# A change to a kernel

A Trainium2 kernel in raw Bass. Each change is traced through the code before it is run; then its result is given, and at the end why.

## The inputs

From the reference program:

~~~python
kernel_name = 'mk_vit_tower_postln_d1_tok_img1024_r4_483d73'
~~~

The reference program's inputs, by name, type and shape:

~~~text
x: float32 [32, 3, 64, 64]
L0_tok_W: float32 [256, 768]
L0_tok_b: float32 [256]
L0_tok_pos_emb: float32 [16, 256]
L0_attn_Wg: float32 [256, 1]
L0_attn_bg: float32 [1]
L0_attn_Wq: float32 [256, 256]
L0_attn_Wk: float32 [256, 16]
L0_attn_Wv: float32 [256, 16]
L0_attn_Wo: float32 [256, 256]
L0_attn_A: float32 [256, 256]
L0_attn_Wb: float32 [256, 256]
L0_attn_Wc: float32 [256, 256]
L0_attn_Dp: float32 [256]
L0_attn_W1: float32 [256, 1024]
L0_attn_b1: float32 [1024]
L0_attn_W2: float32 [1024, 256]
L0_attn_b2: float32 [256]
L0_attn_ln1_w: float32 [256]
L0_attn_ln1_b: float32 [256]
L0_attn_ln2_w: float32 [256]
L0_attn_ln2_b: float32 [256]
L0_attn_skip_gate: float32 [1]
L0_ffn_weight: float32 [256, 256]
~~~

## The kernel

This version passes the check below. Parts that the changes do not touch are left out, as marked.

~~~python
from contextlib import ExitStack
import numpy as np
import concourse.bass as bass
from concourse import mybir
F32 = mybir.dt.float32
F32R = mybir.dt.float32r
ALU = mybir.AluOpType
ACT = mybir.ActivationFunctionType
AX = mybir.AxisListType
P = 128
B = 32
NP = 4
T = NP * NP
PS = 16
CH = 3
D = 256
C = D // P
H = 16
HD = D // H
HPC = P // HD
R = B * T
NT = R // P
TPT = T // NT
KT = CH * PS * PS // P
F = 4 * D
FJ = F // P
TOPK = T // 4
EPS = 1e-5
ROUND = 1.5 * 2.0 ** 23
QMAX, QMIN = 7.0, -8.0
V_HEAD = HPC - 32 // HD
# ... lines 32 to 38 left out
    earlier = (np.arange(T)[None, :] < np.arange(T)[:, None]).astype(np.float32).reshape(1, T * T)
# ... lines 40 to 45 left out
def vit_block(nc, x, tok_W, tok_b, tok_pos, Wg, bg, Wq, Wk, Wv, Wo, A, Wb, Wc, Dp, W1, b1, W2, b2,
              ln1_w, ln1_b, ln2_w, ln2_b, skip_gate, ffn_w, consts, row_sel, out):
    with ExitStack() as ctx:
        def sb(name, shape, dt=F32):
            return ctx.enter_context(nc.sbuf_tensor(name, shape, dt))
        def sem(name):
            return ctx.enter_context(nc.semaphore(name))
# ... lines 53 to 60 left out
        earlier = cst[:, o:o + T * T]
        hadamard = cst[:, o + T * T:]
        a_in = sb("a_in", [P, C, D])
        AT = sb("AT", [P, C, D])
        def carve(tensor, *shapes):
            at, views = 0, []
            for shape in shapes:
                size = int(np.prod(shape))
                names = " ".join("abcd"[:len(shape)])
                views.append(tensor[:, at:at + size].rearrange(f"p ({names}) -> p {names}",
                                                               **dict(zip("abcd", shape))))
                at += size
            return views
# ... lines 74 to 83 left out
        def halves(name, chunks, cols):
            return sb(name + "_hi", [P, chunks, cols], F32R), sb(name + "_lo", [P, chunks, cols], F32R)
        proj_r = sb("proj_r", [P, (FJ + FJ // 2) * D], F32R)
        wb_hi, wb_lo, wq_hi, wq_lo, wkv_hi, wkv_lo = carve(proj_r, *[(C, D)] * 4, *[(C, P)] * 2)
        g2_hi, g2_lo_a = carve(proj_r, (FJ, D), (FJ // 2, D))
        wc_hi, wc_lo = halves("wc", C, D)
# ... lines 90 to 96 left out
        def hidden(p, part, j):
            if p == 0:
                return (g_hi, g_lo)[part][:, j]
            if part == 0:
                return g2_hi[:, j]
            return g2_lo_a[:, j] if j < FJ // 2 else g2_lo_b[:, j - FJ // 2]
# ... lines 103 to 175 left out
        bank = [ctx.enter_context(nc.psum_tensor(f"bank{i}", [P, 512], F32)) for i in range(8)]
        def by_head(w):
            return w.rearrange("p k (h d) -> p k h d", h=HPC)
        def scan_bank(m, par):
            return bank[2 * m + par]
# ... lines 181 to 190 left out
        tok_done, h_ready, var1, rstd1 = sem("tok_done"), sem("h_ready"), sem("var1"), sem("rstd1")
        xhat_ready, xhat_T, xn_c0, xn_c1, xn_split = (
            sem("xhat_ready"), sem("xhat_T"), sem("xn_c0"), sem("xn_c1"), sem("xn_split"))
        wb_split, wkv_split, wq_split, wco_split = sem("wb_split"), sem("wkv_split"), sem("wq_split"), sem("wco_split")
        had_ready, w1_hi_ready, w1_lo_ready, w2_hi_ready, w2_lo_ready = (
# ... lines 196 to 199 left out
        state_m0, state_m1, hid_split = sem("state_m0"), sem("state_m1"), sem("hid_split")
        kv_done, krep_ready, kblk_ready = sem("kv_done"), sem("krep_ready"), sem("kblk_ready")
        vT_ready, vsd_done, vsd_ready = sem("vT_ready"), sem("vsd_done"), sem("vsd_ready")
        vblk_act, vblk_dve, o_rows_done, o_rows_ready = sem("vblk_act"), sem("vblk_dve"), sem("o_rows_done"), sem("o_rows_ready")
# ... lines 204 to 208 left out
        y_done, x2_ready, base2_ready, var2, rstd2 = sem("y_done"), sem("x2_ready"), sem("base2_ready"), sem("var2"), sem("rstd2")
        x2hat_ready, x2hat_T, xn2_c0, xn2_c1, xn2_split = (
            sem("x2hat_ready"), sem("x2hat_T"), sem("xn2_c0"), sem("xn2_c1"), sem("xn2_split"))
        up_done, gelu_done, g_even, g_odd, down_done = (
            sem("up_done"), sem("gelu_done"), sem("g_even"), sem("g_odd"), sem("down_done"))
        tail_rows_ready, var3, rstd3, shift3, h2_ready, h2_T, h2T_hi_s, h2T_lo_s = (
            sem("tail_rows_ready"), sem("var3"), sem("rstd3"), sem("shift3"), sem("h2_ready"), sem("h2_T"), sem("h2T_hi_s"), sem("h2T_lo_s"))
        had_done, quant_ready, quant_T, quantT_ready = sem("had_done"), sem("quant_ready"), sem("quant_T"), sem("quantT_ready")
        wsc_ready, posb_hi_ready, posb_split = sem("wsc_ready"), sem("posb_hi_ready"), sem("posb_split")
        tern_ready, tern_T, ternT_hi_s, ternT_split = sem("tern_ready"), sem("tern_T"), sem("ternT_hi_s"), sem("ternT_split")
        fin_done, var4, rstd4, out_ready, last_out_ready = (
            sem("fin_done"), sem("var4"), sem("rstd4"), sem("out_ready"), sem("last_out_ready"))
        dve_done = sem("dve_done")
        pool_done = sem("pool_done")
        block = ctx.enter_context(nc.Block())
        units = [(c, part) for c in range(CH) for part in ("w", 0, 1)]
        def unit_bank(u):
            return bank[4 + u % 4]
        def pair_cols(p):
            return slice(p * 2 * P, (p + 1) * 2 * P)
        def tile_cols(t):
            return slice(t * P, (t + 1) * P)
        down_bank = [bank[7], bank[4], bank[5], bank[6]]
        def norm1_bank(p, c):
            return bank[(6, 4)[p] + c]
        def norm2_bank(p, c):
            return bank[6] if c == 0 else (bank[7], bank[5])[p]
        def group_patches(engine, c, part):
            half = PS // 2
            src = x_in[:, c].rearrange("p (r j q) -> p j r q", r=PS, j=NP)[:, :, part * half:(part + 1) * half]
            dst = x_by_patch[:, c, part].rearrange("p j (r q) -> p j r q", r=half)
            return (engine.copy if engine is nc.scalar else engine.tensor_copy)(dst, src)
        @block.sync
        def _(sp):
            for c in range(CH):
                if c == 0:
                    sp.dma_start(cst[:, 0:P], consts[:, 0:P]).then_inc(ld_ident, 16)
                sp.dma_start(w_in[:, c], tok_W.rearrange("(a p) (c f) -> p c a f", p=P, c=CH)[:, c]).then_inc(ld_w[c], 16)
                sp.dma_start(x_in[:, c], x.rearrange("b c (i r) w -> c b i (r w)", i=NP)[c]).then_inc(ld_x[c], 16)
            sp.dma_start(fw_in[:], ffn_w.rearrange("(a p) n -> p a n", p=P)).then_inc(ld_fw, 16)
            sp.dma_start(a_in[:], A.rearrange("(a p) n -> p a n", p=P)).then_inc(ld_a, 16)
            sp.dma_start(wb_in[:], Wb.rearrange("(a p) n -> p a n", p=P)).then_inc(ld_wb, 16)
            for dst, src in ((ln1w, ln1_w), (ln1b, ln1_b), (ln2w, ln2_w), (ln2b, ln2_b)):
                sp.dma_start(dst[:], src.rearrange("(a p) -> p a", p=P), allow_slow_non_contiguous=True).then_inc(ld_ln, 16)
            sp.dma_start(wk_in[:], Wk.rearrange("(a p) n -> p a n", p=P)).then_inc(ld_wkv, 16)
            sp.dma_start(wv_in[:], Wv.rearrange("(a p) n -> p a n", p=P)).then_inc(ld_wkv, 16)
            sp.dma_start(wq_in[:], Wq.rearrange("(a p) n -> p a n", p=P)).then_inc(ld_wq, 16)
            sp.dma_start(cst[:, P:], consts[:, P:]).then_inc(ld_cst, 16)
            sp.dma_start(bg_col[:], bg.partition_broadcast(P)).then_inc(ld_gates, 16)
            sp.dma_start(sg_col[:], skip_gate.partition_broadcast(P)).then_inc(ld_gates, 16)
            sp.dma_start(wg_row[:], Wg.rearrange("d a -> (d a)").partition_broadcast(P)).then_inc(ld_gates, 16)
            for dst, src in ((dp_row, Dp), (l1w_row, ln1_w), (l1b_row, ln1_b), (b2_row, b2)):
                sp.dma_start(dst[:], src.partition_broadcast(P)).then_inc(ld_rows, 16)
            sp.dma_start(wc_in[:], Wc.rearrange("(a p) n -> p a n", p=P)).then_inc(ld_wc, 16)
            sp.dma_start(wo_in[:], Wo.rearrange("(a p) n -> p a n", p=P)).then_inc(ld_wo, 16)
            sp.wait_ge(unit_T, len(units))
            sp.dma_start(w1_in[:], W1.rearrange("(a p) n -> p a n", p=P)).then_inc(ld_w1, 16)
            sp.dma_start(b1c[:], b1.rearrange("(a p) -> p a", p=P), allow_slow_non_contiguous=True).then_inc(ld_w1, 16)
            sp.dma_start(w2_in[:], W2.rearrange("(a p) n -> p a n", p=P)).then_inc(ld_w2, 16)
            for t in range(NT):
                if t < NT - 1:
                    sp.wait_ge(out_ready, t + 1)
                else:
                    sp.wait_ge(last_out_ready, 1)
                sp.dma_start(out[:, TPT * t:TPT * (t + 1), :].rearrange("b k d -> k b d"), o_rows[:, t]).then_inc(stored, 16)
            sp.wait_ge(stored, 16 * NT)
        @block.tensor
        def _(pe):
            def tr(dst, src, identity=None):
                return nc.tensor.transpose(dst, src, ident if identity is None else identity)
            def product(dst, lhs, rhs, first=True, last=True, check=False, parts=((0, 0), (1, 0), (0, 1))):
                passes = [(i, a, b) for a, b in parts for i in range(len(lhs))
                          if lhs[i][a] is not None and rhs[i][b] is not None]
                for n, (i, a, b) in enumerate(passes):
                    ins = nc.tensor.matmul(dst, lhs[i][a], rhs[i][b], start=first and n == 0,
                                           stop=last and n == len(passes) - 1, skip_group_check=check)
                return ins
            rhs_hi_part, rhs_lo_part = ((0, 0), (1, 0)), ((0, 1),)
            def unit_transposes(u):
                c, part = units[u]
                if u >= 4:
                    pe.wait_ge(unit_lo, u - 3)
                dst = unit_bank(u)
                if part == "w":
                    pe.wait_ge(ld_w[c], 16)
                    for hf in range(2):
                        for a in range(C):
                            k = hf * C + a
                            ins = tr(dst[:, k * P:(k + 1) * P], w_in[:, c, a, hf * P:(hf + 1) * P])
                else:
                    if part == 0:
                        pe.wait_ge(x_grouped_dve, c + 1)
                    elif c == 0:
                        pe.wait_ge(x_grouped_act, 1)
                    else:
                        pe.wait_ge(x_grouped_pool, c)
                    for j in range(NP):
                        ins = tr(dst[:, j * P:(j + 1) * P], x_by_patch[:, c, part, j])
                ins.then_inc(unit_T, 1)
            def patch_product(k, p):
                c, part = k // 2, k % 2
                pe.wait_ge(unit_lo, 3 * c + part + 2)
                for t in (2 * p, 2 * p + 1):
                    ins = product(bank[t][:, 0:D], [(xT_hi[:, k, tile_cols(t)], xT_lo[:, k, tile_cols(t)])],
                                  [(tokWT_hi[:, k], tokWT_lo[:, k])], first=(k == 0), last=(k == KT - 1))
                    if k == KT - 1:
                        ins.then_inc(tok_done, 1)
            pe.wait_ge(ld_ident, 16)
            for u in (0, 1, 2, 3):
                unit_transposes(u)
            def place_product(p):
                pe.wait_ge(posb_split, 1)
                for t in (2 * p, 2 * p + 1):
                    product(bank[t][:, 0:D], [(sel_hi[:, tile_cols(t)], None)], [(posb_hi, posb_lo)],
                            first=False, last=False)
            def norm1_transposes(p):
                if p == 0:
                    pe.wait_ge(unit_lo, 8)
                else:
                    pe.wait_ge(unit_lo, 9)
                    pe.wait_ge(a_ready, 1)
                for t in (2 * p, 2 * p + 1):
                    pe.wait_ge(xhat_ready, t + 1)
                    for c in range(C):
                        ins = tr(norm1_bank(p, c)[:, t % 2 * P:(t % 2 + 1) * P], xhat[:, t, c * P:(c + 1) * P])
                ins.then_inc(xhat_T, 1)
            patch_product(0, 0)
            unit_transposes(4)
            unit_transposes(5)
            patch_product(1, 0)
            unit_transposes(6)
            unit_transposes(7)
            unit_transposes(8)
            place_product(0)
            for k in range(2, KT):
                patch_product(k, 0)
            patch_product(0, 1)
            place_product(1)
            for k in range(1, KT - 2):
                patch_product(k, 1)
            pe.wait_ge(ld_a, 16)
            for k in range(C):
                for a in range(C):
                    ins = tr(bank[5][:, (2 * k + a) * P:(2 * k + a + 1) * P], a_in[:, a, k * P:(k + 1) * P])
            ins.then_inc(a_T, 1)
            norm1_transposes(0)
            for k in range(KT - 2, KT):
                patch_product(k, 1)
            def scan_inputs(p, par, parts, first, last):
                for m in range(C):
                    rhs = [tuple(v[:, k, pair_cols(p)].rearrange("q (u e b) -> q u e b", e=2, b=B)[:, :, par, :]
                                 for v in (xn_hi, xn_lo)) for k in range(C)]
                    lhs = [(wb_hi[:, k, m * P:(m + 1) * P], wb_lo[:, k, m * P:(m + 1) * P]) for k in range(C)]
                    ins = product(scan_bank(m, par)[:, p * P:(p + 1) * P], lhs, rhs, first=first, last=last, check=True,
                                  parts=parts)
                return ins
            xn_pairs = [(xn_hi[:, k], xn_lo[:, k]) for k in range(C)]
            def queries(m, p, done, parts=rhs_hi_part + rhs_lo_part):
                ins = product(bank[6 + m][:, pair_cols(p)], [(wq_hi[:, k, m * P:(m + 1) * P], wq_lo[:, k, m * P:(m + 1) * P])
                                                             for k in range(C)],
                              [(hi[:, pair_cols(p)], lo[:, pair_cols(p)]) for hi, lo in xn_pairs],
                              first=(parts[0] == (0, 0)), last=(parts[-1] == (0, 1)), parts=parts)
                if p == 1:
                    ins.then_inc(done, 1)
            pe.wait_ge(wq_split, 1)
            pe.wait_ge(xn_c0, 2)
            pe.wait_ge(xn_c1, 2)
            queries(0, 0, q0_done, rhs_hi_part)
            queries(1, 0, q1_done, rhs_hi_part)
            pe.wait_ge(wb_split, 1)
            pe.wait_ge(h_ready, NT)
            for par in range(2):
                scan_inputs(0, par, rhs_hi_part, True, False)
            pe.wait_ge(xn_split, 1)
            for par in range(2):
                scan_inputs(0, par, rhs_lo_part, False, False).then_inc(pre_done, 1)
            norm1_transposes(1)
            def scan_step(t):
                dst = [scan_bank(m, t % 2)[:, t // 2 * B:(t // 2 + 1) * B] for m in range(C)]
                for k, state in ((0, state_m0), (1, state_m1)):
                    pe.wait_ge(state, t)
                    for m in range(C):
                        ins = nc.tensor.matmul(dst[m], AT[:, k, m * P:(m + 1) * P], hid[:, k, (t - 1) * B:t * B],
                                               start=False, stop=(k == 1), skip_group_check=True)
                        if k == 1:
                            ins.then_inc((step_m0, step_m1)[m], 1)
            def scores(n):
                pe.wait_ge(q0_ready, 1)
                pe.wait_ge(q1_ready, 1)
                pe.wait_ge(kblk_ready, HPC)
                for b in range(16 * n, 16 * n + 16):
                    i, q = b % 16 // 4, b % 4
                    ins = nc.tensor.matmul(bank[6 + n][32 * q:32 * q + 32, i * P:(i + 1) * P],
                                           qT[:, b].rearrange("p c t -> p (c t)"),
                                           kblk[:, b].rearrange("p h s -> p (h s)"), start=True, stop=True)
                ins.then_inc(s_done, 1)
            scan_step(1)
            queries(0, 0, q0_done, rhs_lo_part)
            queries(1, 0, q1_done, rhs_lo_part)
            pe.wait_ge(wkv_split, 1)
            pe.wait_ge(xn_split, 2)
            product(bank[4][:, :], [(wkv_hi[:, k], wkv_lo[:, k]) for k in range(C)], xn_pairs).then_inc(kv_done, 1)
            scan_step(2)
            queries(0, 1, q0_done)
            scan_step(3)
            pe.wait_ge(vT_ready, 1)
            for t in range(NT):
                ins = tr(bank[5][:, t * HD:(t + 1) * HD], vT[:, t * P:(t + 1) * P], ident[0:HD, 0:HD])
            ins.then_inc(vm_T, 1)
            queries(1, 1, q1_done)
            scan_step(4)
            pe.wait_ge(krep_ready, 2)
            pe.wait_ge(vm_ready, 1)
            nc.tensor.matmul(bank[4][:, :], spread, v_masked.rearrange("p e t d -> p (e t d)"),
                             start=True, stop=True).then_inc(vsd_done, 1)
            scan_step(5)
            scores(0)
            scan_step(6)
            scores(1)
            scan_step(7)
            scan_inputs(1, 0, rhs_hi_part + rhs_lo_part, False, True)
            def probs_to_keys(n):
                pe.wait_ge(exp_done, n + 1)
                for i in range(4):
                    ins = tr(bank[6 + n][:, i * P:(i + 1) * P],
                             prob[:, n, i * 8:i * 8 + 8, :].rearrange("p h s -> p (h s)"))
                ins.then_inc(pT_done, 1)
            def attend(n):
                pe.wait_ge(pT_ready, n + 1)
                pe.wait_ge((vblk_act, vblk_dve)[n], HPC)
                for b in range(16 * n, 16 * n + 16):
                    i, q = b % 16 // 4, b % 4
                    ins = nc.tensor.matmul(bank[6 + n][32 * q:32 * q + 32, i * P:(i + 1) * P], pT[:, b * 32:(b + 1) * 32],
                                           vblk[n][:, b % 16].rearrange("p h d -> p (h d)"), start=True, stop=True)
                ins.then_inc(o_rows_done, 1)
            def heads_to_features(n):
                pe.wait_ge(o_rows_ready, n + 1)
                for i in range(4):
                    ins = tr(bank[6 + n][:, i * P:(i + 1) * P], head_rows[:, n, i * P:(i + 1) * P])
                ins.then_inc(o_done, 1)
            def mix_dst(t):
                return bank[4 + t // 2][:, (t % 2) * D:(t % 2 + 1) * D]
            def mix_states(t, last=False):
                if t < 2:
                    pe.wait_ge(vsd_ready, 1)
                else:
                    pe.wait_ge(vm_ready, 1)
                pe.wait_ge(hid_split, t + 1)
                pe.wait_ge(wco_split, 1)
                ins = product(mix_dst(t), [(hid_hi[:, k, tile_cols(t)], hid_lo[:, k, tile_cols(t)]) for k in range(C)],
                              [(wc_hi[:, k], wc_lo[:, k]) for k in range(C)], first=(t % 2 == 0), last=last, check=True)
                if last:
                    ins.then_inc(y_done, 1)
            def mix_heads(t, last=True):
                pe.wait_ge(wco_split, 2)
                pe.wait_ge(o_lo, 2)
                ins = product(mix_dst(t), [(oT_hi[:, k, tile_cols(t)], oT_lo[:, k, tile_cols(t)]) for k in range(C)],
                              [(wo_hi[:, k], wo_lo[:, k]) for k in range(C)], first=False, last=last, check=True)
                if last:
                    ins.then_inc(y_done, 1)
            probs_to_keys(0)
            scan_step(8)
            scan_inputs(1, 1, rhs_hi_part + rhs_lo_part, False, True)
            probs_to_keys(1)
            attend(0)
            scan_step(9)
            attend(1)
            mix_states(0)
            heads_to_features(0)
            scan_step(10)
            heads_to_features(1)
            mix_states(1)
            scan_step(11)
            mix_heads(0)
            mix_heads(1)
            scan_step(12)
            mix_states(2)
            mix_heads(2)
            scan_step(13)
            pe.wait_ge(tern_ready, 1)
            pe.wait_ge(x2_ready, 2)
            for k in range(C):
                for a in range(C):
                    ins = tr(bank[4][:, (2 * k + a) * P:(2 * k + a + 1) * P], tern[:, a, k * P:(k + 1) * P])
            ins.then_inc(tern_T, 1)
            scan_step(14)
            def norm2_transposes(p):
                pe.wait_ge(x2hat_ready, 2 * p + 2)
                if p == 0:
                    pe.wait_ge(o_lo, 2)
                else:
                    pe.wait_ge(x2_ready, NT)
                    pe.wait_ge(xn2_c0, 2)
                for t in range(2):
                    for c in range(C):
                        ins = tr(norm2_bank(p, c)[:, t * P:(t + 1) * P], x2hat[:, 2 * p + t, c * P:(c + 1) * P])
                ins.then_inc(x2hat_T, 1)
            def up(p, j, parts=rhs_hi_part + rhs_lo_part):
                n = p * FJ + j
                if parts[0] == (0, 0):
                    if n < 4:
                        pe.wait_ge((state_m0, state_m1)[j // 2], T - 1 + j % 2)
                        pe.wait_ge(w1_hi_ready, 2)
                        pe.wait_ge(w1_lo_ready, 1)
                    if n >= 4:
                        pe.wait_ge(gelu_done, n - 3)
                    if j == 0:
                        pe.wait_ge(xn2_c0, 2 * p + 1)
                        pe.wait_ge(xn2_c1, 2 * p + 1)
                if parts[-1] == (0, 1):
                    pe.wait_ge(xn2_split, p + 1)
                ins = product(bank[j % 4][:, (j // 4) * D:(j // 4 + 1) * D],
                              [(w1_hi[:, k, j * P:(j + 1) * P], w1_lo[:, k, j * P:(j + 1) * P]) for k in range(C)],
                              [(xn2_hi[:, p, k], xn2_lo[:, p, k]) for k in range(C)],
                              first=(parts[0] == (0, 0)), last=(parts[-1] == (0, 1)), parts=parts)
                if parts[-1] == (0, 1):
                    ins.then_inc(up_done, 1)
            def down(t, chunks=range(FJ)):
                p, i = t // 2, t % 2
                pe.wait_ge(w2_hi_ready, 4)
                pe.wait_ge(w2_lo_ready, 4)
                if t == 0:
                    pe.wait_ge(xn2_c1, 2)
                elif t == 1:
                    pe.wait_ge(ternT_split, 1)
                elif t == 2:
                    pe.wait_ge(xn2_c1, 4)
                else:
                    pe.wait_ge(xn2_c0, 4)
                for j in chunks:
                    pe.wait_ge((g_even, g_odd)[j % 2], p * FJ // 2 + j // 2 + 1)
                    ins = product(down_bank[t][:, 0:D], [tuple(hidden(p, part, j)[:, i * P:(i + 1) * P] for part in (0, 1))],
                                  [(w2_hi[:, j], w2_lo[:, j])], first=(j == 0), last=(j == FJ - 1))
                if chunks[-1] == FJ - 1:
                    ins.then_inc(down_done, 1)
            def tail_transposes(t):
                pe.wait_ge(tail_rows_ready, t + 1)
                for c in range(C):
                    ins = tr(down_bank[t][:, c * P:(c + 1) * P], tail_rows[:, t, c * P:(c + 1) * P])
                ins.then_inc(h2_T, 1)
            def rotate(t):
                pe.wait_ge(had_ready, 1)
                pe.wait_ge(h2T_lo_s, t + 1)
                product(down_bank[t][:, 0:D], [(h2T_hi[:, t, k], h2T_lo[:, t, k]) for k in range(C)],
                        [(had[:, k], None) for k in range(C)]).then_inc(had_done, 1)
            def quant_transposes(t):
                pe.wait_ge(quant_ready, t + 1)
                for c in range(C):
                    ins = tr(down_bank[t][:, c * P:(c + 1) * P], quant[:, t, c * P:(c + 1) * P])
                ins.then_inc(quant_T, 1)
            def ternary(t):
                pe.wait_ge(quantT_ready, t + 1)
                product(down_bank[t][:, 0:D], [(quantT[:, t, k], None) for k in range(C)],
                        [(ternT_hi[:, k], ternT_lo[:, k]) for k in range(C)]).then_inc(fin_done, 1)
            norm2_transposes(0)
            scan_step(15)
            mix_heads(3, last=False)
            for j in (0, 2, 1):
                up(0, j, rhs_hi_part)
            for j in (0, 1):
                up(0, j, rhs_lo_part)
            mix_states(3, last=True)
            up(0, 2, rhs_lo_part)
            up(0, 3)
            for j in range(4, FJ):
                up(0, j)
            down(0, range(0, 2))
            norm2_transposes(1)
            down(0, range(2, FJ))
            for part in (rhs_hi_part, rhs_lo_part):
                for j in (0, 1):
                    up(1, j, part)
            tail_transposes(0)
            down(1, range(0, 4))
            up(1, 2)
            down(1, range(4, FJ))
            up(1, 3)
            rotate(0)
            up(1, 4)
            tail_transposes(1)
            up(1, 5)
            up(1, 6)
            up(1, 7)
            quant_transposes(0)
            down(2, range(0, 2))
            rotate(1)
            down(2, range(2, 4))
            ternary(0)
            down(2, range(4, 6))
            down(2, range(6, FJ))
            quant_transposes(1)
            down(3, range(0, 2))
            tail_transposes(2)
            ternary(1)
            down(3, range(2, 4))
            rotate(2)
            down(3, range(4, FJ))
            tail_transposes(3)
            quant_transposes(2)
            rotate(3)
            ternary(2)
            quant_transposes(3)
            ternary(3)
        @block.scalar
        def _(act):
            def unit_views(u):
                c, part = units[u]
                if part == "w":
                    dst = [v[:, 2 * c:2 * c + 2].rearrange("p k n -> p (k n)") for v in (tokWT_hi, tokWT_lo)]
                    return unit_bank(u)[:, :], *dst
                src = unit_bank(u)[:, :].rearrange("p (j b i) -> p j i b", j=NP, i=NP)
                return src, *[v[:, 2 * c + part].rearrange("p (i j b) -> p j i b", i=NP, j=NP) for v in (xT_hi, xT_lo)]
# ... lines 621 to 630 left out
            def token_rows(t):
                act.wait_ge(tok_done, t + 1)
                nc.scalar.copy(h[:, t], bank[t][:, 0:D]).then_inc(h_ready, 1)
            def weights_hi(load, n, pairs, done):
                act.wait_ge(load, n)
                for dst, src in pairs:
                    ins = nc.scalar.copy(dst, src)
                ins.then_inc(done, 1)
            weights_hi(ld_wb, 16, [(wb_hi[:], wb_in[:])], wb_hi_ready)
            weights_hi(ld_wkv, 32, [(heads, w[:].unsqueeze(2).to_broadcast(heads.shape))
                                    for w, heads in ((wk_in, by_head(wkv_hi)[:, :, 0:V_HEAD]),
                                                     (wv_in, by_head(wkv_hi)[:, :, V_HEAD:]))], wkv_hi_ready)
            token_rows(0)
            token_rows(1)
            weights_hi(ld_wq, 16, [(wq_hi[:], wq_in[:])], wq_hi_ready)
            act.wait_ge(ld_ln, 64)
            def norm1(p):
                act.wait_ge(xhat_T, p + 1)
                for dst in (xn_hi, xn):
                    nc.scalar.activation(dst[:, 0, pair_cols(p)], norm1_bank(p, 0)[:, 0:2 * P], ACT.Identity,
                                         scale=ln1w[:, 0:1], bias=ln1b[:, 0:1]).then_inc(xn_c0, 1)
            def down_weights_hi(j):
                weights_hi(ld_w2, 16, [(w2_hi[:, j:j + 2], w2_in[:, j:j + 2])], w2_hi_ready)
            def tanh_step(t):
                for m, (step, state) in enumerate(((step_m0, state_m0), (step_m1, state_m1))):
                    if t == 0:
                        act.wait_ge(pre_done, 1)
                    else:
                        act.wait_ge(step, t)
                    nc.scalar.activation(hid[:, m, t * B:(t + 1) * B], scan_bank(m, t % 2)[:, t // 2 * B:(t // 2 + 1) * B],
                                         ACT.Tanh).then_inc(state, 1)
            def copy_after(ready, n, dst, src, done):
                act.wait_ge(ready, n)
                nc.scalar.copy(dst, src).then_inc(done, 1)
            def states_hi(t):
                act.wait_ge(state_m0, TPT * (t + 1))
                act.wait_ge(state_m1, TPT * (t + 1))
                nc.scalar.copy(hid_hi[:, :, tile_cols(t)], hid[:, :, tile_cols(t)]).then_inc(hid_hi_ready, 1)
            def exp_half(n):
                act.wait_ge(s_shifted, n + 1)
                v = prob[:, n].rearrange("p h s -> p (h s)")
                nc.scalar.activation(v, v, ACT.Exp).then_inc(exp_done, 1)
# ... lines 673 to 683 left out
            krep_sb = krep.rearrange("p (b s) -> p s b", b=B)
            copy_after(kv_done, 1, krep_sb[0:V0], kv[0:V0], krep_ready)
            copy_after(kv_done, 1, krep_sb[V0:P], kv[0:P - V0], krep_ready)
            tanh_step(2)
            copy_after(kv_done, 1, vT.rearrange("p (b s) -> p s b", b=B), kv[V0:V0 + HD], vT_ready)
            weights_hi(ld_wc, 16, [(wc_hi[:], wc_in[:])], wco_hi_ready)
            tanh_step(3)
# ... lines 691 to 701 left out
            def block_values_first(heads):
                act.wait_ge(vsd_ready, 1)
                act.wait_ge(wb_split, 1)
                act.wait_ge(wq_split, 1)
                act.wait_ge(wco_split, 2)
                for e in heads:
                    nc.scalar.activation(vblk[0][:, :, e], v_sd[:, 0:B // 2], ACT.Copy,
                                         scale=mask_v[:, e:e + 1]).then_inc(vblk_act, 1)
# ... lines 710 to 727 left out
            def heads_hi(n):
                act.wait_ge(o_done, n + 1)
                for c in range(C):
                    ins = nc.scalar.copy(
                        oT_hi[:, c].rearrange("p (t b) -> p b t", b=B)[:, 16 * n:16 * n + 16],
                        bank[6 + n][:, :].rearrange("p (b c t) -> p b c t", c=C, t=T)[:, :, c])
                ins.then_inc(o_hi, 1)
# ... lines 735 to 742 left out
            tanh_step(14)
            def norm2(p, parts=(xn2_hi, xn2)):
                act.wait_ge(x2hat_T, p + 1)
                for dst in parts:
                    nc.scalar.activation(dst[:, p, 0], norm2_bank(p, 0)[:, 0:2 * P], ACT.Identity,
                                         scale=ln2w[:, 0:1], bias=ln2b[:, 0:1]).then_inc(xn2_c0, 1)
            def gelu(p, j):
                n = p * FJ + j
                act.wait_ge(up_done, n + 1)
                if n >= FJ:
                    act.wait_ge((g_even, g_odd)[j % 2], j // 2 + 1)
                for dst in (g[:, j], hidden(p, 0, j)):
                    ins = nc.scalar.activation(dst, bank[j % 4][:, (j // 4) * D:(j // 4 + 1) * D], ACT.Gelu,
                                               bias=b1c[:, j:j + 1])
                ins.then_inc(gelu_done, 1)
            def tail_hi(t):
                act.wait_ge(h2_T, t + 1)
                nc.scalar.copy(h2T_hi[:, t].rearrange("p k n -> p (k n)"), down_bank[t][:, 0:D]).then_inc(h2T_hi_s, 1)
            def tail_norm(t):
                act.wait_ge(shift3, t + 1)
                nc.scalar.activation(h2[:, t], tail_rows[:, t], ACT.Identity, scale=rstd[:, t:t + 1],
                                     bias=shift_tail[:, t:t + 1]).then_inc(h2_ready, 1)
            def last_norm(t):
                act.wait_ge(rstd4, t + 1)
                nc.scalar.activation(o_rows[:, t], f_rows[:, t], ACT.Identity, scale=rstd[:, t:t + 1],
                                     bias=shift_tail[:, t:t + 1]).then_inc(out_ready, 1)
            def quant_copy(t):
                act.wait_ge(quant_T, t + 1)
                nc.scalar.activation(quantT[:, t].rearrange("p k n -> p (k n)"), down_bank[t][:, 0:D], ACT.Copy,
                                     bias=-ROUND).then_inc(quantT_ready, 1)
# ... lines 773 to 803 left out
        def _(dve):
            count = [0]
            def step(ins):
                ins.then_inc(dve_done, 1)
                count[0] += 1
                return count[0]
            def after(n):
                dve.wait_ge(dve_done, n)
            def lo_part(dst, full, hi):
                return nc.vector.tensor_tensor(dst, full, hi.bitcast(F32), ALU.subtract)
# ... lines 814 to 836 left out
            def moments(rows, t):
                after(step(nc.vector.bn_stats(stats[:, t], rows)))
                return step(nc.vector.bn_aggr(mv[:, t], stats[:, t]))
            def norm1_moments(t):
                dve.wait_ge(h_ready, t + 1)
                return moments(h[:, t], t)
            def norm1_variance(p, n_moments):
                after(n_moments)
                nc.vector.tensor_scalar(var[:, 2 * p:2 * p + 2], mv[:, 2 * p:2 * p + 2, 1], EPS, None,
                                        ALU.add).then_inc(var1, 1)
            def norm1_rows(p):
                dve.wait_ge(rstd1, p + 1)
                for t in (2 * p, 2 * p + 1):
                    nc.vector.tensor_scalar(xhat[:, t], h[:, t], mv[:, t, 0:1], rstd[:, t:t + 1],
                                            ALU.subtract, ALU.mult).then_inc(xhat_ready, 1)
            def norm1_features(p):
                dve.wait_ge(xhat_T, p + 1)
                dve.wait_ge(ld_ln, 64)
                for dst in (xn_hi, xn):
                    nc.vector.tensor_scalar(dst[:, 1, pair_cols(p)], norm1_bank(p, 1)[:, 0:2 * P],
                                            ln1w[:, 1:2], ln1b[:, 1:2], ALU.mult, ALU.add).then_inc(xn_c1, 1)
            def norm1_rest(p):
                dve.wait_ge(xn_c0, 2 * p + 2)
                dve.wait_ge(xn_c1, 2 * p + 2)
                lo_part(xn_lo[:, :, pair_cols(p)], xn[:, :, pair_cols(p)], xn_hi[:, :, pair_cols(p)]).then_inc(xn_split, 1)
            norm1_moments(0)
# ... lines 863 to 902 left out
            def split_states(t):
                dve.wait_ge(hid_hi_ready, t + 1)
                lo_part(hid_lo[:, :, tile_cols(t)], hid[:, :, tile_cols(t)], hid_hi[:, :, tile_cols(t)]).then_inc(hid_split, 1)
            def shift(n):
                dve.wait_ge(s_done, n + 1)
                dve.wait_ge(tern_ready, 1)
                s = bank[6 + n][:, :].rearrange("p (h s) -> p h s", s=T)
                after(step(nc.vector.tensor_reduce(smax[:, n], s, AX.X, ALU.max)))
                nc.vector.tensor_tensor(prob[:, n], s, smax[:, n].unsqueeze(2).to_broadcast([P, 32, T]),
                                        ALU.subtract).then_inc(s_shifted, 1)
            def sums(n):
                dve.wait_ge(exp_done, n + 1)
                after(step(nc.vector.tensor_reduce(ssum[:, n], prob[:, n], AX.X, ALU.add)))
                return step(nc.vector.reciprocal(srec[:, n], ssum[:, n]))
            def scale_heads(n, n_sum):
                dve.wait_ge(o_rows_done, n + 1)
                after(n_sum)
                nc.vector.tensor_tensor(head_rows[:, n].rearrange("p (h d) -> p h d", d=HD),
                                        bank[6 + n][:, :].rearrange("p (h d) -> p h d", d=HD),
                                        srec[:, n].unsqueeze(2).to_broadcast([P, 32, HD]), ALU.mult).then_inc(o_rows_ready, 1)
            def block_values_last():
                dve.wait_ge(vsd_ready, 1)
                dve.wait_ge(s_done, 1)
                for e in range(HPC):
                    nc.vector.tensor_scalar(vblk[1][:, :, e], v_sd[:, B // 2:B], mask_v[:, e:e + 1],
                                            None, ALU.mult).then_inc(vblk_dve, 1)
# ... lines 929 to 946 left out
            def heads_lo(n):
                dve.wait_ge(o_hi, n + 1)
                for c in range(C):
                    ins = lo_part(oT_lo[:, c].rearrange("p (t b) -> p b t", b=B)[:, 16 * n:16 * n + 16],
                                  bank[6 + n][:, :].rearrange("p (b c t) -> p b c t", c=C, t=T)[:, :, c],
                                  oT_hi[:, c].rearrange("p (t b) -> p b t", b=B)[:, 16 * n:16 * n + 16])
                ins.then_inc(o_lo, 1)
            def residual(t):
                dve.wait_ge(skip_ready, t + 1)
                dve.wait_ge(hc_ready, t + 1)
                return step(nc.vector.scalar_tensor_tensor(skip[:, t], skip[:, t], m_rows[:, t:t + 1], hc[:, t],
                                                           ALU.mult, ALU.add))
# ... lines 959 to 966 left out
            def add_mixed(p):
                dve.wait_ge(y_done, 2 * p + 2)
                for t in (2 * p, 2 * p + 1):
                    nc.vector.scalar_tensor_tensor(x2[:, t], bank[4 + p][:, (t % 2) * D:(t % 2 + 1) * D],
                                                   m_rows[:, t:t + 1], skip[:, t], ALU.mult, ALU.add).then_inc(x2_ready, 1)
                for t in (2 * p, 2 * p + 1):
                    dve.wait_ge(x2_ready, t + 1)
                    n = moments(x2[:, t], t)
                after(n)
                nc.vector.tensor_scalar(var[:, 2 * p:2 * p + 2], mv[:, 2 * p:2 * p + 2, 1], EPS, None,
                                        ALU.add).then_inc(var2, 1)
            def norm2(p):
                dve.wait_ge(rstd2, p + 1)
                for t in (2 * p, 2 * p + 1):
                    nc.vector.tensor_scalar(x2hat[:, t], x2[:, t], mv[:, t, 0:1], rstd[:, t:t + 1],
                                            ALU.subtract, ALU.mult).then_inc(x2hat_ready, 1)
            def split_norm2(p):
                dve.wait_ge(x2hat_T, p + 1)
                for dst in (xn2_hi, xn2):
                    nc.vector.tensor_scalar(dst[:, p, 1], norm2_bank(p, 1)[:, 0:2 * P], ln2w[:, 1:2], ln2b[:, 1:2],
                                            ALU.mult, ALU.add).then_inc(xn2_c1, 1)
                if p == 0:
                    split_states(3)
                dve.wait_ge(xn2_c0, 2 * p + 2)
                dve.wait_ge(xn2_c1, 2 * p + 2)
                lo_part(xn2_lo[:, p], xn2[:, p], xn2_hi[:, p]).then_inc(xn2_split, 1)
            def split_gelu(p, j):
                dve.wait_ge(gelu_done, p * FJ + j + 1)
                lo_part(hidden(p, 1, j), g[:, j], hidden(p, 0, j)).then_inc(g_even, 1)
            def tail_sum(t):
                dve.wait_ge(down_done, t + 1)
                dve.wait_ge(base2_ready, t + 1)
                nc.vector.tensor_tensor(tail_rows[:, t], down_bank[t][:, 0:D], base2[:, t],
                                        ALU.add).then_inc(tail_rows_ready, 1)
            def tail_stats(t):
                dve.wait_ge(tail_rows_ready, t + 1)
                return step(nc.vector.bn_stats(stats[:, t], tail_rows[:, t]))
            def aggregate(t, n_stats):
                after(n_stats)
                return step(nc.vector.bn_aggr(mv[:, t], stats[:, t]))
            def add_eps(t, n_aggr, done):
                after(n_aggr)
                nc.vector.tensor_scalar(var[:, t:t + 1], mv[:, t, 1:2], EPS, None, ALU.add).then_inc(done, 1)
            def tail_moments(t):
                add_eps(t, aggregate(t, tail_stats(t)), var3)
            def tail_lo(t):
                dve.wait_ge(h2T_hi_s, t + 1)
                lo_part(h2T_lo[:, t].rearrange("p k n -> p (k n)"), down_bank[t][:, 0:D],
                        h2T_hi[:, t].rearrange("p k n -> p (k n)")).then_inc(h2T_lo_s, 1)
            def row_size(t):
                dve.wait_ge(had_done, t + 1)
                return step(nc.vector.tensor_reduce(amax[:, t:t + 1], down_bank[t][:, 0:D], AX.X, ALU.max,
                                                 apply_absolute_value=True))
            def quantum(t, n_size):
                dve.wait_ge(rstd3, t + 1)
                after(n_size)
                return step(nc.vector.tensor_scalar(qstep[:, t:t + 1], amax[:, t:t + 1], 1.0 / QMAX, floor3[:, t:t + 1],
                                                    ALU.mult, ALU.max))
            def invert(t, n_quantum):
                after(n_quantum)
                return step(nc.vector.reciprocal(qinv[:, t:t + 1], qstep[:, t:t + 1]))
            n_qscale = []
            def scale_rows(t, n_inverse):
                after(n_inverse)
                return step(nc.vector.tensor_scalar(quant[:, t], down_bank[t][:, 0:D], qinv[:, t:t + 1], QMAX,
                                                    ALU.mult, ALU.min))
            def round_rows(t, n_scaled):
                after(n_scaled)
                nc.vector.tensor_scalar(quant[:, t], quant[:, t], QMIN, ROUND, ALU.max, ALU.add).then_inc(quant_ready, 1)
                n_qscale.append(step(nc.vector.tensor_tensor(qscale[:, t:t + 1], qstep[:, t:t + 1], rstd[:, t:t + 1],
                                                             ALU.mult)))
            def quantise(t, n_size):
                round_rows(t, scale_rows(t, invert(t, quantum(t, n_size))))
            def last_sum(t):
                dve.wait_ge(fin_done, t + 1)
                dve.wait_ge(h2_ready, t + 1)
                after(n_qscale[t])
                return step(nc.vector.scalar_tensor_tensor(f_rows[:, t], down_bank[t][:, 0:D], qscale[:, t:t + 1],
                                                           h2[:, t], ALU.mult, ALU.add))
            def last_stats(t, n_sum):
                after(n_sum)
                return step(nc.vector.bn_stats(stats[:, t], f_rows[:, t]))
            def last_moments(t, n_sum):
                add_eps(t, aggregate(t, last_stats(t, n_sum)), var4)
            def last_norm(t):
                dve.wait_ge(rstd4, t + 1)
                nc.vector.tensor_scalar(o_rows[:, t], f_rows[:, t], mv[:, t, 0:1], rstd[:, t:t + 1],
                                        ALU.subtract, ALU.mult).then_inc(last_out_ready, 1)
# ... lines 1055 to 1105 left out
        def _(pool):
            count = [0]
            def step(ins):
                ins.then_inc(pool_done, 1)
                count[0] += 1
                return count[0]
            def after(n):
                pool.wait_ge(pool_done, n)
            def lo_part(hi_ready, n, full, hi, lo, done):
                pool.wait_ge(hi_ready, n)
                nc.gpsimd.tensor_tensor(lo, full, hi.bitcast(F32), ALU.subtract).then_inc(done, 1)
            def inverse_root(t, n, ready, value, done):
                pool.wait_ge(ready, value)
                nc.gpsimd.tensor_tensor(rstd[:, t:t + n], var[:, t:t + n], neg_half[:, 0:n], ALU.pow).then_inc(done, 1)
# ... lines 1120 to 1126 left out
            def tail_scale(t, ready):
                pool.wait_ge(ready, t + 1)
                after(step(nc.gpsimd.tensor_tensor(rstd[:, t:t + 1], var[:, t:t + 1], neg_half[:, 0:1], ALU.pow)))
            def tail_shift(t, done):
                nc.gpsimd.tensor_scalar(shift_tail[:, t:t + 1], mv[:, t, 0:1], rstd[:, t:t + 1], -1.0,
                                        ALU.mult, ALU.mult).then_inc(done, 1)
            def block_norm(t):
                tail_scale(t, var3)
                nc.gpsimd.tensor_scalar(floor3[:, t:t + 1], var[:, t:t + 1], rstd[:, t:t + 1], 1e-5 / QMAX,
                                        ALU.mult, ALU.mult).then_inc(rstd3, 1)
                tail_shift(t, shift3)
            def result_norm(t):
                if t < NT - 1:
                    tail_scale(t, var4)
                    tail_shift(t, rstd4)
                else:
                    inverse_root(t, 1, var4, t + 1, rstd4)
            def ternary_part(dst, a, threshold, compare):
                return step(nc.gpsimd.tensor_scalar(dst[:, a], fw_in[:, a], wsc[:, threshold, a:a + 1], wsc[:, 0, a:a + 1],
                                                    compare, ALU.mult))
# ... lines 1147 to 1151 left out
            for w, heads in ((wk_in, slice(0, V_HEAD)), (wv_in, slice(V_HEAD, HPC))):
                hi, lo = by_head(wkv_hi)[:, :, heads].bitcast(F32), by_head(wkv_lo)[:, :, heads]
                ins = nc.gpsimd.tensor_tensor(lo, w[:].unsqueeze(2).to_broadcast(lo.shape), hi, ALU.subtract)
            ins.then_inc(wkv_split, 1)
# ... lines 1156 to 1178 left out
            def weights_down_lo(j):
                pool.wait_ge(w2_hi_ready, j // 2 + 1)
                nc.gpsimd.tensor_tensor(w2_lo[:, j:j + 2], w2_in[:, j:j + 2], w2_hi[:, j:j + 2].bitcast(F32),
                                        ALU.subtract).then_inc(w2_lo_ready, 1)
            def base(t):
                pool.wait_ge(x2_ready, t + 1)
                nc.gpsimd.tensor_tensor(base2[:, t], x2[:, t], hb2[:, t], ALU.add).then_inc(base2_ready, 1)
            def split_gelu(p, j):
                pool.wait_ge(gelu_done, p * FJ + j + 1)
                nc.gpsimd.tensor_tensor(hidden(p, 1, j), g[:, j], hidden(p, 0, j).bitcast(F32),
                                        ALU.subtract).then_inc(g_odd, 1)
# ... lines 1190 to 1214 left out
_INS = ['x', 'L0_tok_W', 'L0_tok_b', 'L0_tok_pos_emb', 'L0_attn_Wg', 'L0_attn_bg', 'L0_attn_Wq', 'L0_attn_Wk',
# ... lines 1216 to 1218 left out
def kernel(**inputs):
# ... lines 1220 to 1222 left out
    from concourse.bass_utils import run_bass_kernel_spmd as _run
    nc = _bacc.Bacc("TRN2", target_bir_lowering=False, num_devices=1)
    arrays, args = {}, []
    consts, row_sel = shape_constants()
    given = [(name, inputs[name]) for name in _INS] + [("consts", consts), ("row_sel", row_sel)]
    for name, value in given:
        a = _np.ascontiguousarray(value)
        arrays[f"in_{name}_dram"] = a
        args.append(nc.dram_tensor(f"in_{name}_dram", a.shape, _mybir.dt.from_np(a.dtype), kind="ExternalInput").ap())
    args.append(nc.dram_tensor("out_0_dram", (B, T, D), F32, kind="ExternalOutput").ap())
# ... lines 1233 to 1236 left out
~~~

## The check

Each version is built for the chip and then run in the instruction-level simulator with its race detector on. The run must end, and the outputs must be finite and agree with the reference within bounds. A version can fail by a data race, a semaphore race, a deadlock, NaN or inf, wrong values, a read of memory that it has not written, or a refusal by the build. The simulator fills memory that was never written with NaN and refuses most reads of bytes that still belong to an earlier tile.

## Change 1, to the kernel above

~~~diff
--- before.py
+++ after.py
@@ -406,8 +406,12 @@
             queries(0, 0, q0_done, rhs_lo_part)
             queries(1, 0, q1_done, rhs_lo_part)
             pe.wait_ge(wkv_split, 1)
+            pe.wait_ge(xn_c0, 4)
+            pe.wait_ge(xn_c1, 3)
+            wkv_pairs = [(wkv_hi[:, k], wkv_lo[:, k]) for k in range(C)]
+            product(bank[4][:, :], wkv_pairs, xn_pairs, last=False, parts=rhs_hi_part)
             pe.wait_ge(xn_split, 2)
-            product(bank[4][:, :], [(wkv_hi[:, k], wkv_lo[:, k]) for k in range(C)], xn_pairs).then_inc(kv_done, 1)
+            product(bank[4][:, :], wkv_pairs, xn_pairs, first=False, parts=rhs_lo_part).then_inc(kv_done, 1)
             scan_step(2)
             queries(0, 1, q0_done)
             scan_step(3)
~~~

### Trace

1. The diff has one hunk, in the tensor queue between `queries(1, 0, q1_done, rhs_lo_part)` and `scan_step(2)`.
 - It adds `pe.wait_ge(xn_c0, 4)` and `pe.wait_ge(xn_c1, 3)`.
 - It names the weight list `wkv_pairs`, from `wkv_hi` and `wkv_lo`.
 - It adds a product into `bank[4][:, :]` with `parts=rhs_hi_part` and `last=False`, ahead of `pe.wait_ge(xn_split, 2)`.
 - It reduces the product after that wait to `first=False, parts=rhs_lo_part`, still with `then_inc(kv_done, 1)`.

2. Matmul list. `product` builds passes "for a, b in parts for i in range(len(lhs))".
 - Before: (0,0) for k=0,1, then (1,0) for k=0,1, then (0,1) for k=0,1, six matmuls, start on the first and stop on the sixth.
 - After: the first call issues (0,0) k=0,1 and (1,0) k=0,1, with start only at n=0 and stop nowhere because `last=False`. The second issues (0,1) k=0,1, with start nowhere and stop at n=1.
 - The concatenation is the same six matmuls with the same flags. The Trainium skill (PSUM) says that a matmul without first_mm adds where the bit is set. The first matmul covers 128 partitions and 512 columns, so every later one adds. Sums and their order are unchanged.

3. Does the open group meet another start in bank 4? Between the two calls only `pe.wait_ge(xn_split, 2)` is issued, so no other matmul intervenes. After the group come `scan_step(2)`, which writes `scan_bank(m, 0)`, banks 0 and 2, and `queries(0, 1, q0_done)`, which writes bank 6. No other clear touches bank 4 while the group is open.

4. Are the `xn_hi` bytes written before the early read? The first call reads `xn_hi[:, 0]` and `xn_hi[:, 1]`, all 512 columns.
 - Chunk 0: ScalarE's `norm1(p)` loops `for dst in (xn_hi, xn)`, each with `.then_inc(xn_c0, 1)`. Values are 1 = hi p0, 2 = xn p0, 3 = hi p1, 4 = xn p1. Waiting for 4 covers both hi writes.
 - Chunk 1: `norm1_features(p)` on VectorE has the same loop order on `xn_c1`: 1 = hi p0, 2 = xn p0, 3 = hi p1, 4 = xn p1. Waiting for 3 covers hi p1, columns 256 to 511.
 - Could a count of 3 be made up of other increments? The printed incrementers of `xn_c1` are on VectorE alone, whose queue the skill calls strict FIFO, each increment attached to its own instruction. The third is hi p1, so the threshold is met by one set of writes.

5. Is bank 4 free when the early start overwrites it? `norm1_bank(p, c)` is `bank[(6, 4)[p] + c]`: p=1 gives bank 4 for c=0 and bank 5 for c=1.
 - Bank 4's readers for p=1 are the two ScalarE activations, into `xn_hi` and into `xn`. The second is increment 4 of `xn_c0`. A wait of 3 would have left it reading; the wait is 4, so both reads have ended.
 - VectorE's outstanding fourth instruction, `xn` p1, reads `norm1_bank(1, 1)`, bank 5. The new product does not touch bank 5, so the different thresholds match the banks.
 - Older use of bank 4 is units 0, 4 and 8, and `norm1_transposes(1)` waited on `unit_lo` 9 before writing it. Those transposes are earlier TensorE writes, and the skill has matmuls completing in program order.

6. What can run beside the early four matmuls? VectorE may be writing `xn[:, 1, 256:512]` and then, in `norm1_rest(1)`, `xn_lo[:, :, 256:512]` from `xn` and `xn_hi`. The early passes use rhs index 0 only, so `xn_lo` is not read. `xn_hi` is read by both sides, and `xn` is live beside `xn_hi` in that subtract, so it is a separate buffer.

7. Weights: `pe.wait_ge(wkv_split, 1)` still precedes both calls. GpSimd's subtract that raises it reads `wkv_hi` and writes `wkv_lo`; the increment sits on the second of its two instructions. The pool lines before it are left out; the position of this wait relative to the reads has not moved.

8. The lo passes read `xn_lo` for both pairs. `xn_split` reaches 2 at the end of `norm1_rest(1)`, and the wait still stands before them.

9. Can the new waits block for ever? `norm1_rest(1)` itself waits for `xn_c0` 4 and `xn_c1` 4 before raising `xn_split` to 2. The old wait at this same queue position already required both. No PE instruction is moved behind a later one, and the counts 4 and 3 are reachable, so no cycle arises.

10. Consumers: `copy_after(kv_done, 1, ...)` reads bank 4 only after the increment, which is attached to the sixth matmul. `kv_done` is still raised once, so no reader sees the partial sum.

11. Operands are the same F32R views and one full bank of 512 fp32 columns; `rhs_hi_part`, `rhs_lo_part` and `xn_pairs` are defined earlier in the same function. The riskiest new access is the early start into bank 4 against ScalarE's second `norm1(1)` read, closed by `pe.wait_ge(xn_c0, 4)`. No fault was found; the forecast is that the version passes.

Verdict before the run: it passes the check (chance of passing: 95 in 100).

### Result

The version passed the check.

## Why change 1 passed

A near version failed with a data race:

~~~text
PsumBankConflict: PSUM bank conflict (core 0): PE WRITE(bank4) and the earlier Activation READ(bank4) both use PSUM bank 4, partitions 0-31, and nothing orders them: the earlier instruction is Activation instruction #27 and engine PE is only synchronized with Activation instructions through #26.
Prior Instruction I-1047 : ACT Activation out=[dt.float32@xn_space_set+256:[[1024, 128], [1, 256]]] in=[dt.float32@bank4_set:[[512, 128], [1, 256]], dt.float32@ln1b_set:[[2, 128], [1, 1]], dt.float32@ln1w_set:[[2, 128], [1, 1]], 0] func=ActivationFunctionType.Identity  update:S[xn_c0]++1
[cut]
~~~

From that version to this one:

~~~diff
--- before.py
+++ after.py
@@ -407,5 +407,5 @@
             queries(1, 0, q1_done, rhs_lo_part)
             pe.wait_ge(wkv_split, 1)
-            pe.wait_ge(xn_c0, 3)
+            pe.wait_ge(xn_c0, 4)
             pe.wait_ge(xn_c1, 3)
             wkv_pairs = [(wkv_hi[:, k], wkv_lo[:, k]) for k in range(C)]
~~~

The easiest place to break is the early start of the keys/values product into `bank[4]`. For p=1, `norm1_bank(1, 0)` is `bank[4]`, and ScalarE's `norm1` reads it twice, `for dst in (xn_hi, xn)`, each read adding one to `xn_c0`. Increment 3 marks the `xn_hi` read done and increment 4 the `xn` read. The first added matmul overwrites that bank, so `pe.wait_ge(xn_c0, 4)` keeps it right, although the `xn_hi` data is complete at 3.

The near version waited for 3. Its message names a PE write of bank 4 against an earlier Activation read whose output is `xn_space_set+256` and whose update is `S[xn_c0]++1`: the second p=1 read, the one PE had not waited for ("only synchronized with Activation instructions through #26", the read being #27). In the original kernel `pe.wait_ge(xn_split, 2)` stood ahead of the product, and `norm1_rest(1)` waits for `xn_c0` 4 first.

The threshold 3 on `xn_c1` suffices: VectorE's remaining read is of `norm1_bank(1, 1)`, `bank[5]`. The rule, from the message and the Trainium skill on PSUM, is that TensorE may not write a bank and quadrant while another engine reads it.

The trace in hindsight. The forecast was right. Step 5 decided it: it counted `xn_c0` to 4, tied the fourth increment to the second read of `bank[4]`, and stated that "A wait of 3 would have left it reading", which the near version's message confirms. Step 4 showed that the data alone needs only 3 on each semaphore, and step 2's recount of four and two matmuls holds. Step 7 partly rested on left-out Pool lines, and said so; the wait on `wkv_split` is unmoved. The pass shows, for the simulator, that a group left open across `pe.wait_ge(xn_split, 2)` builds and accumulates; chip behaviour of the split group was not run, though the skill's accumulate flags support it.

To carry over. When a matmul that starts a group is moved ahead of a wait, check the wait against the last read of that PSUM bank's earlier contents as well as against the write of its operands; the two can need different counts of one semaphore.
